# A change to a kernel

A Trainium2 kernel in Tile. Each change is traced through the code before it is run; then its result is given, and at the end why.

## The inputs

From the reference program:

~~~python
kernel_name = 'mk_prb_d1_jaxref_r4_eb16c9'
_drawn_inputs = setup_inputs
def setup_inputs(seed: int=0):
    np.random.seed(seed)
    _w = jnp.asarray
    def _L0_attn_setup():
        import jax, jax.numpy as jnp
        import numpy as np
        D_MODEL = 256
        STATE_DIM = 64
        BATCH = 4
        SEQ_LEN = 1024
        key = jax.random.key(seed)
        k_u, k_B, k_C = jax.random.split(key, 3)
        u = jax.random.normal(k_u, (BATCH, SEQ_LEN, D_MODEL), dtype=jnp.float32)
        log_lambda = jnp.linspace(2.94, 4.6, STATE_DIM, dtype=jnp.float32)
        B_w = jax.random.normal(k_B, (STATE_DIM, D_MODEL), dtype=jnp.float32) / np.sqrt(D_MODEL)
        C_w = jax.random.normal(k_C, (D_MODEL, STATE_DIM), dtype=jnp.float32) / np.sqrt(STATE_DIM)
        D = jnp.ones((D_MODEL,), dtype=jnp.float32)
        return {'u': u, 'log_lambda': log_lambda, 'B_w': B_w, 'C_w': C_w, 'D': D}
    _L0_attn_in = _L0_attn_setup()
    def _L0_ffn_setup():
        import jax, jax.numpy as jnp
        import numpy as np
        B, S, D, E, F = (4, 512, 256, 8, 1024)
        MIN_CAPACITY = 4
        def _make_waff():
            g = D // E
            scale = E / D
            w = np.zeros((E, D), np.float32)
            for i in range(E):
                w[i, i * g:(i + 1) * g] = scale
            return jnp.asarray(w)
        key = jax.random.key(seed)
        ks = jax.random.split(key, 6)
        inputs = jax.random.normal(ks[0], (B, S, D), dtype=jnp.float32)
        W1 = jax.random.normal(ks[1], (E, D, F), dtype=jnp.float32) * (1.0 / np.sqrt(D))
        b1 = jnp.zeros((E, F), dtype=jnp.float32)
        W2 = jax.random.normal(ks[2], (E, F, D), dtype=jnp.float32) * (1.0 / np.sqrt(F))
        b2 = jnp.zeros((E, D), dtype=jnp.float32)
        return {'inputs': inputs, 'waff': _make_waff(), 'W1': W1, 'b1': b1, 'W2': W2, 'b2': b2, 'affinity_threshold': jnp.float32(0.5)}
    _L0_ffn_in = _L0_ffn_setup()
    _d = {'L0_attn_u': _L0_attn_in['u'], 'L0_attn_log_lambda': _L0_attn_in['log_lambda'], 'L0_attn_B_w': _L0_attn_in['B_w'], 'L0_attn_C_w': _L0_attn_in['C_w'], 'L0_attn_D': _L0_attn_in['D'], 'L0_ffn_waff': _L0_ffn_in['waff'], 'L0_ffn_W1': _L0_ffn_in['W1'], 'L0_ffn_b1': _L0_ffn_in['b1'], 'L0_ffn_W2': _L0_ffn_in['W2'], 'L0_ffn_b2': _L0_ffn_in['b2'], 'L0_ffn_affinity_threshold': _L0_ffn_in['affinity_threshold']}
    _x0 = _d['L0_attn_u']
    _d['L0_attn_u'] = jax.random.normal(jax.random.fold_in(jax.random.key(seed), 1), (16, 512, 256), dtype=_x0.dtype)
    del _x0
    return _d
def setup_inputs(seed=0):
    import zlib
    import numpy as np
    out = dict(_drawn_inputs(seed))
    spreads = {'L0_attn_D': (1.0, 0.2), 'L0_ffn_b1': (0.0, 0.302), 'L0_ffn_b2': (0.0, 0.1)}
    factors = {}
    for name, (base, spread) in spreads.items():
        noise = np.random.default_rng([zlib.crc32(name.encode()), seed]).standard_normal(out[name].shape)
        drawn = base * np.exp(spread * noise) if base else spread * noise
        out[name] = jnp.asarray(drawn.astype(out[name].dtype))
    for name, factor in factors.items():
        out[name] = (out[name] * factor).astype(out[name].dtype)
    return out
~~~

## The kernel

This version passes the check below. Parts that the changes do not touch are left out, as marked.

~~~python
from contextlib import ExitStack
import concourse.bass as bass
import concourse.tile as tile
from concourse import mybir
from concourse._compat import with_exitstack
from concourse.masks import make_identity
F32 = mybir.dt.float32
BF16 = mybir.dt.bfloat16
I32 = mybir.dt.int32
AF = mybir.ActivationFunctionType
ALU = mybir.AluOpType
AX = mybir.AxisListType
P = 128
B, S, D = 16, 512, 256
NS = 64
NE = 8
NF = 1024
NC = S // P
NT = B * NC
NTOK = B * S
ND = D // P
NFC = NF // P
HB = B // 2
HT = NT // 2
HTOK = NTOK // 2
PAIR = 2 * P
NP1 = 9
NP2 = (NTOK - NP1 * PAIR) // PAIR
NSING = (NTOK - NP1 * PAIR + NE * (P - 1)) // P - 2 * NP2
NG2 = NP2 + NSING
NSELDOM = 2
NHI1 = 2 * NP1
NHI2 = 2 * NP2 + NSING
WROW = ND * NF + NFC * D + NFC
NST = 4
ROW = NST + D
FAR = 16384.0
BIG = 8192.0
LN_EPS = 1e-5
NPART = 4
NPROJ = ND * (NS + NE)
NCST = NPROJ + 1 + D
AFF_EPS = 1e-9
MIN_CAPACITY = 4.0
CH = 8
# ... lines 46 to 58 left out
):
    nc = tc.nc
    PSUM = bass.MemoryType.PSUM
    dram = ctx.enter_context(tc.tile_pool(name="dram", bufs=1, space=bass.MemoryType.DRAM))
    row_d = dram.tile([NTOK, ROW], F32, name="row_d")
    st_d = dram.tile([HTOK, NST], F32, name="st_d")
    z_d = dram.tile([NE, D], F32, name="z_d")
    x_rows = xp.rearrange("q p (k d) -> (q p k) d", d=D)
    const = ctx.enter_context(tc.tile_pool(name="const", bufs=1))
    wpool = ctx.enter_context(tc.tile_pool(name="wpool", bufs=3))
    xsp = ctx.enter_context(tc.tile_pool(name="xs", bufs=3))
    hid = ctx.enter_context(tc.tile_pool(name="hid", bufs=2))
    held = ctx.enter_context(tc.tile_pool(name="held", bufs=NP1))
    ps_x = ctx.enter_context(tc.tile_pool(name="ps_x", bufs=1, space=PSUM))
    ps_h = ctx.enter_context(tc.tile_pool(name="ps_h", bufs=2, space=PSUM))
    ps_o = ctx.enter_context(tc.tile_pool(name="ps_o", bufs=1, space=PSUM))
    ps_f = ctx.enter_context(tc.tile_pool(name="ps_f", bufs=1, space=PSUM))
    ps_m = ctx.enter_context(tc.tile_pool(name="ps_m", bufs=1, space=PSUM))
    front_pools = ExitStack()
    fcon = front_pools.enter_context(tc.tile_pool(name="fcon", bufs=1))
    ident = const.tile([P, P], F32, name="ident")
    make_identity(nc, ident)
    ones = const.tile([P, P], F32, name="ones")
    nc.gpsimd.memset(ones, 1.0)
    csts = fcon.tile([P, NPROJ + 1], F32, name="csts")
    wcat = csts[:, :NPROJ].rearrange("p (dc n) -> p dc n", dc=ND)
    cw_sb = fcon.tile([P, D], F32, name="cw_sb")
    d_sb = const.tile([P, D], F32, name="d_sb")
    lam = const.tile([P, 1], F32, name="lam")
    thr_sb = const.tile([P, 1], F32, name="thr_sb")
    b1_sb = const.tile([P, NE, NFC], F32, name="b1_sb")
    b2_sb = const.tile([NE, D], F32, name="b2_sb")
    nc.scalar.dma_start(out=csts, in_=cst[:, : NPROJ + 1])
    nc.scalar.dma_start(out=cw_sb, in_=cst[:, NPROJ + 1 :])
    def load_late():
        nc.sync.dma_start(out=d_sb, in_=dskip.partition_broadcast(P))
        nc.sync.dma_start(out=thr_sb, in_=thr.partition_broadcast(P))
        nc.sync.dma_start(out=b1_sb, in_=b1.rearrange("p (e c) -> p e c", e=NE))
        nc.sync.dma_start(out=b2_sb, in_=b2)
    def iota(pattern, name, mult=0, base=0, dt=F32):
        t = const.tile([P] + [n for _, n in pattern], dt, name=name)
        nc.gpsimd.iota(t, pattern, base=base, channel_multiplier=mult, allow_small_or_imprecise_dtypes=True)
        return t
    vals = const.tile([P, 2, HT, 2], BF16, name="vals")
# ... lines 103 to 105 left out
    v_f = const.tile([P, 1], F32, name="v_f")
# ... lines 107 to 110 left out
    vals6 = vals.rearrange("p h (c q s) k -> p h c q s k", c=NC, s=2)
    for hf in range(2):
        nc.vector.tensor_copy(vals6[:, hf, :, :, :, 0], u_i.unsqueeze(2).to_broadcast([P, NC, HB // 2, 2]))
        nc.vector.tensor_scalar(vals6[:, hf, :, :, :, 1], v_t[:, hf], v_f, None, ALU.add)
    nc.scalar.activation(lam, csts[:, NPROJ:], AF.Exp, scale=-1.0)
    nc.vector.tensor_scalar_add(lam, lam, 1.0)
    nc.vector.reciprocal(lam, lam)
    ones_s = const.tile([P, S], F32, name="ones_s")
    nc.vector.memset(ones_s, 1.0)
    lam_all = fcon.tile([P, S], F32, name="lam_all")
    nc.vector.tensor_scalar(lam_all, ones_s, lam, None, ALU.mult)
    proj = fcon.tile([P, ND, NS + 32], F32, name="proj")
    nc.vector.memset(proj, 0.0)
    wmean = fcon.tile([P, NS + NE], F32, name="wmean")
    wn = const.tile([P, NE], F32, name="wn")
    with tc.tile_pool(name="ps_w", bufs=1, space=PSUM) as ps_w:
        pw = ps_w.tile([P, 2, NS + NE], F32, name="pw")
        for dc in range(ND):
            nc.tensor.matmul(out=pw[:, 0, :], lhsT=ones, rhs=wcat[:, dc, :], start=(dc == 0), stop=(dc == ND - 1))
        nc.vector.tensor_scalar(wmean, pw[:, 0, :], -1.0 / D, None, ALU.mult)
        for dc in range(ND):
            nc.vector.tensor_add(proj[:, dc, 0 : NS + NE], wcat[:, dc, :], wmean)
        wsq = fcon.tile([P, ND, NE], F32, name="wsq")
        nc.vector.tensor_mul(wsq, wcat[:, :, NS:], wcat[:, :, NS:])
        for dc in range(ND):
            nc.tensor.matmul(out=pw[:, 1, :NE], lhsT=ones, rhs=wsq[:, dc, :], start=(dc == 0), stop=(dc == ND - 1))
        wss = const.tile([P, NE], F32, name="wss")
        nc.vector.tensor_copy(wss, pw[:, 1, :NE])
        wr = const.tile([P, NE], F32, name="wr")
        nc.scalar.activation(wn, wss, AF.Sqrt)
        nc.vector.tensor_scalar_max(wr, wn, 1e-30)
        nc.vector.reciprocal(wr, wr)
        nc.vector.tensor_mul(wr, wr, wss)
        nc.vector.tensor_add(wn, wn, wr)
        nc.vector.tensor_scalar_mul(wn, wn, 0.25 * D**0.5)
    iota_e = iota([[1, NE]], "iota_e", base=-NE)
    iota_g = iota([[1, NP2]], "iota_g")
    iota_lo = iota([[1, P]], "iota_lo", dt=BF16)
    iota_hi = iota([[1, NHI2]], "iota_hi", dt=BF16)
    ones_b = const.tile([P, P], BF16, name="ones_b")
    nc.vector.tensor_copy(ones_b, ones)
    tri = const.tile([P, P], BF16, name="tri")
    nc.gpsimd.affine_select(
        out=tri, in_=ones_b, compare_op=ALU.is_gt, fill=0.0, base=0, pattern=[[1, P]], channel_multiplier=-1
    )
    mvr = const.tile([P, B, NC, NST], F32, name="mvr")
    eps4 = const.tile([P, 1], F32, name="eps4")
    nc.vector.memset(eps4, 0.25 * LN_EPS)
    half = const.tile([P, 1], F32, name="half")
    nc.vector.memset(half, 0.5)
    one = const.tile([P, 1], F32, name="one")
    nc.vector.memset(one, 1.0)
    numr = const.tile([P, S], F32, name="numr")
    aff = const.tile([P, 2, NC, HB, NE], F32, name="aff")
    disp = const.tile([P, 2, HT, NE], BF16, name="disp")
    rank = const.tile([P, 2, NE, HT], F32, name="rank")
    base1 = const.tile([P, NE], F32, name="base1")
    lo1 = const.tile([P, NT, P], BF16, name="lo1")
    pt1 = const.tile([P, HT, 2, NHI1], BF16, name="pt1")
    lo = const.tile([P, 2, HT], F32, name="lo")
    n1 = const.tile([P, NE], F32, name="n1")
    p1 = const.tile([P, NE], F32, name="p1")
    inv1 = const.tile([P, NHI1], I32, name="inv1")
    out1 = const.tile([P, NHI1], I32, name="out1")
    inv_g = const.tile([P, NHI2], I32, name="inv_g")
    inv_s = const.tile([P, NHI2], I32, name="inv_s")
    gei1 = const.tile([P, NP1], I32, name="gei1")
    gei2 = const.tile([P, NG2], I32, name="gei2")
    singles = const.tile([P, 1], I32, name="singles")
    mslot1 = const.tile([P, NHI1], F32, name="mslot1")
    mslot2 = const.tile([P, NHI2], F32, name="mslot2")
    call = const.tile([P, D], F32, name="call")
    lead = [0.0]
    def pe(work):
        lead[0] += work
    def dve(work):
        lead[0] -= work
    NQ = B // 2
    known, nparts = {}, {}
    xts, x4s, burs, hTs, halfs, prss, rows_out = {}, {}, {}, {}, {}, {}, {}
    def load_x(q, x4=None):
        for h in range(2):
            t = x4[h] if x4 else fx.tile([P, NC, D], F32, name="x4", bufs=4)
            nc.sync.dma_start(out=t, in_=xp[q].rearrange("p (h c d) -> p h c d", h=2, c=NC)[:, h])
            x4s[q, h] = t
    def load_xt(q, xt2=None):
        xts[q] = xt2 or fx.tile([P, 2, ND, S], F32, name="xt2", bufs=2)
        nc.sync.dma_start(out=xts[q], in_=xt[q].rearrange("p (h dc s) -> p h dc s", h=2, dc=ND))
    def project(q, parts=(0, 1)):
        for part in parts:
            pb = (ps_m, ps_f)[part].tile([P, S], F32, name="pb", tag="mf"[part])
            pe(1.9)
            m = (32, NS)[part]
            cols = slice(0, NS) if part else slice(NS, NS + m)
            for dc in range(ND):
                for h in range(2):
                    nc.tensor.matmul(
                        out=pb[h * m : (h + 1) * m, :],
                        lhsT=proj[:, dc, cols],
                        rhs=xts[q][:, h, dc, :],
                        start=(dc == 0),
                        stop=(dc == ND - 1),
                    )
            if part:
                burs[q] = held.tile([P, S], F32, name="bur", tag="y")
                nc.scalar.copy(burs[q], pb)
                continue
            npart = nparts[q] = fin.tile([2 * m, S], F32, name="npart", bufs=3)
            nc.scalar.copy(npart, pb[: 2 * m, :])
            if q >= NQ // 2:
                for h in range(2):
                    k = 2 * q + h
                    nc.scalar.dma_start(out=numr[k * NE : (k + 1) * NE, :], in_=npart[h * m : h * m + NE, :])
    def products_of(q):
        if "pn" not in known:
            known["pn"] = [ps_h.tile([P, NC, HB // 2, NE], F32, name=f"pn{h}", tag="ph") for h in range(2)]
        for h in range(2):
            rows = slice(h * 32, h * 32 + NE)
            for c in range(NC):
                nc.tensor.transpose(
                    known["pn"][h][:, c, q, :], nparts[q][rows, c * P : (c + 1) * P], ident[rows, rows]
                )
    def moments(q, parts=(0, 1)):
        for h in parts:
            st = fin.tile([P, NC, 6], F32, name="st", bufs=2)
            for c in range(NC):
                nc.vector.bn_stats(out=st[:, c, :], in_=x4s[q, h][:, c, :])
            for c in range(NC):
                nc.vector.bn_aggr(out=mvr[:, 2 * q + h, c, 0:2], in_=st[:, c, :])
            dve(1.8)
    def roots(q):
        r0 = fin.tile([P, 2, NC], F32, name="r0", bufs=4)
        r2 = fin.tile([P, 2, NC], F32, name="r2", bufs=4)
        var = mvr[:, 2 * q : 2 * (q + 1), :, 1]
        nc.vector.tensor_scalar(r2, var, 0.25, 0.25 * LN_EPS, ALU.mult, ALU.add)
        sd = mvr[:, 2 * q : 2 * (q + 1), :, 3]
        if q >= NQ // 2:
            root = half.unsqueeze(1).to_broadcast([P, 2, NC])
            nc.gpsimd.tensor_tensor(r0, r2, root, ALU.pow)
            r3 = fin.tile([P, 2, NC], F32, name="r3", bufs=2)
            nc.gpsimd.tensor_scalar_max(r3, var, 1e-30)
            nc.gpsimd.tensor_tensor(sd, r3, root, ALU.pow)
        else:
            nc.scalar.activation(r0, var, AF.Sqrt, scale=0.25, bias=eps4)
            nc.scalar.activation(sd, var, AF.Sqrt)
        halfs[q] = r0, r2
    def inverses(q):
        r0, r2 = halfs[q]
        r1 = fin.tile([P, 2, NC], F32, name="r1", bufs=2)
        nc.vector.reciprocal(r1, r0)
        nc.vector.tensor_mul(r1, r1, r2)
        nc.vector.tensor_add(r1, r1, r0)
        nc.vector.reciprocal(mvr[:, 2 * q : 2 * (q + 1), :, 2], r1)
        if q < NQ // 2:
            nc.gpsimd.dma_start(
                out=st_d[2 * q * S : 2 * (q + 1) * S, :].rearrange("(p t) k -> p (t k)", p=P),
                in_=mvr[:, 2 * q : 2 * (q + 1), :, :].rearrange("p b c k -> p (b c k)"),
            )
    def scaled(q, bank=None, tag="f"):
        prs = (bank or ps_f).tile([P, NC, P], F32, name="prs", tag=tag)
        pe(1.1)
        for c in range(NC):
            for h in range(2):
                nc.tensor.matmul(
                    out=prs[h * NS : (h + 1) * NS, c, :],
                    lhsT=mvr[:, 2 * q + h, c, 2:3].to_broadcast([P, NS]),
                    rhs=ident,
                    start=True,
                    stop=True,
                )
        prss[q] = prs
    def recur(q):
        dve(2.4)
        nc.vector.tensor_mul(burs[q], burs[q], prss[q].rearrange("n c p -> n (c p)"))
        hT = hTs[q] = fin.tile([P, S], F32, name="hT", bufs=3)
        nc.vector.tensor_tensor_scan(
            out=hT, data0=lam_all, data1=burs[q], initial=0.0, op0=ALU.mult, op1=ALU.add
        )
    def outputs(q, parts=(0, 1)):
        hTc = hTs[q].rearrange("n (c p) -> n c p", c=NC)
        if 0 in parts:
            rows_out[q] = fin.tile([P, 2, NC, ROW], F32, name="yrow", bufs=2)
            nc.scalar.copy(rows_out[q][:, :, :, 0:NST], mvr[:, 2 * q : 2 * (q + 1), :, :])
        for c2 in parts:
            pe(1.5)
            py = [ps_y.tile([P, 2, D], F32, name=f"py{h}") for h in range(2)]
            for k in range(2):
                c = 2 * c2 + k
                for h in range(2):
                    rows = slice(h * NS, (h + 1) * NS)
                    nc.tensor.matmul(
                        out=py[h][:, k, :], lhsT=hTc[rows, c, :], rhs=cw_sb[rows, :], start=True, stop=True
                    )
            for h in range(2):
                nc.scalar.copy(rows_out[q][:, h, 2 * c2 : 2 * c2 + 2, NST:], py[h])
        if 1 in parts:
            nc.scalar.dma_start(
                out=row_d[2 * q * S : 2 * (q + 1) * S, :].rearrange("(p t) d -> p (t d)", p=P),
                in_=rows_out[q].rearrange("p h c d -> p (h c d)"),
            )
    def urgent():
        return tc.high_priority()
    def small(pool, name, n=NE):
        return pool.tile([P, n], F32, name=name)
    def shifted(pool, name, v, add, bits):
        i = pool.tile([P, NE], I32, name=f"{name}_i")
        r = small(pool, name)
        nc.vector.tensor_scalar(i, v, float(add), None, ALU.add)
        nc.vector.tensor_single_scalar(i, i, bits, ALU.logical_shift_right)
        nc.vector.tensor_copy(r, i)
        return r
    def summed(pool, name, v):
        r = small(pool, name)
        nc.vector.tensor_tensor_scan(
            out=r, data0=ones_s[:, :NE], data1=v, initial=0.0, op0=ALU.mult, op1=ALU.add
        )
        return r
    def ranks(hf, rt, banks, tags):
        shape = [P, NC, HB]
        full = [P, HT, NE]
        def stat(k):
            return mvr[:, hf * HB : (hf + 1) * HB, :, k].rearrange("p b c -> p c b")
        xi = rt.tile(shape, F32, name="xi")
        nc.vector.tensor_scalar_max(xi, stat(3), 1e-30)
        nc.vector.reciprocal(xi, xi)
        nc.vector.tensor_mul(xi, xi, stat(1))
        yield 0.8
        nc.vector.tensor_add(xi, xi, stat(3))
        nc.vector.tensor_mul(xi, xi, stat(2))
        den = rt.tile(full, F32, name="den", tag="den")
        nc.vector.tensor_tensor(
            den,
            xi.rearrange("p c b -> p (c b)").unsqueeze(2).to_broadcast(full),
            wn.unsqueeze(1).to_broadcast(full),
            ALU.mult,
        )
        nc.vector.tensor_scalar_add(den, den, AFF_EPS)
        yield 1.2
        nc.vector.reciprocal(den, den)
        yield 1.8
        nc.vector.tensor_tensor(
            den.rearrange("p (c b) e -> p c b e", c=NC),
            den.rearrange("p (c b) e -> p c b e", c=NC),
            stat(2).unsqueeze(3).to_broadcast([P, NC, HB, NE]),
            ALU.mult,
        )
        yield 0.5
        if hf:
            pn = banks[0].tile([P, NC, HB * NE], F32, name="pn", tag=tags[0])
            rows = slice(hf * HB * NE, (hf + 1) * HB * NE)
            numc = numr.rearrange("k (c p) -> k c p", c=NC)
            for c in range(NC):
                nc.tensor.transpose(pn[:, c, :], numc[rows, c, :], ident[rows, rows])
            yield None
        aff3 = aff[:, hf].rearrange("p c b e -> p (c b) e")
        if hf:
            nc.vector.tensor_tensor(aff3, den, pn.rearrange("p c (b e) -> p (c b) e", e=NE), ALU.mult)
        else:
            for h in range(2):
                nc.vector.tensor_tensor(
                    aff[:, hf].rearrange("p c (q h) e -> p c q h e", h=2)[:, :, :, h],
                    den.rearrange("p (c q h) e -> p c q h e", c=NC, h=2)[:, :, :, h],
                    known["pn"][h],
                    ALU.mult,
                )
        if hf:
            known["affinities"] = True
        best = rt.tile([P, HT], F32, name="best")
        bneg = rt.tile(full, F32, name="bneg", tag="bneg")
        nc.vector.tensor_reduce(best, aff3, AX.X, ALU.max)
        yield 1.0
        e_neg3 = iota_e.unsqueeze(1).to_broadcast(full)
        nc.vector.tensor_tensor(bneg, aff3, best.unsqueeze(2).to_broadcast(full), ALU.is_equal)
        nc.vector.tensor_mul(bneg, bneg, e_neg3)
        yield 1.0
        nc.vector.tensor_reduce(best, bneg, AX.X, ALU.min)
        nc.vector.tensor_tensor(disp[:, hf], best.unsqueeze(2).to_broadcast(full), e_neg3, ALU.is_equal)
        yield 1.0
        yield None
        by_e = disp[:, hf].rearrange("p t e -> p e t")
        pr = banks[1].tile([P, 2, NE, HT], F32, name="pp", tag=tags[1])
        nc.tensor.matmul(out=pr[:, 1], lhsT=ones_b, rhs=by_e, start=True, stop=True)
        nc.tensor.matmul(out=pr[:, 0], lhsT=tri, rhs=by_e, start=True, stop=True)
        yield None
        run = rt.tile([P, NE, HT], F32, name="run")
# ... lines 396 to 403 left out
        ex = rt.tile([P, NE, HT], F32, name="ex")
# ... lines 405 to 413 left out
    def experts_of(rt, tag, g_e, ge_i, ends):
        for g0, n, end in ends:
            ge = rt.tile([P, n, NE], F32, name=f"ge{tag}{g0}")
            nc.vector.tensor_tensor(
                ge,
                end.unsqueeze(1).to_broadcast([P, n, NE]),
                iota_g[:, :n].unsqueeze(2).to_broadcast([P, n, NE]),
                ALU.is_le,
            )
            nc.vector.tensor_reduce(g_e[:, g0 : g0 + n], ge, AX.X, ALU.add)
        nc.vector.tensor_scalar_min(ge_i, g_e, float(NE - 1))
    def halves(rt, tag, slot, n):
        s_i = rt.tile([P, n], I32, name=f"s_i{tag}")
        hi = rt.tile([P, n], F32, name=f"hi{tag}")
        nc.vector.tensor_copy(s_i, slot)
        nc.vector.tensor_single_scalar(s_i, s_i, 7, ALU.logical_shift_right)
        nc.vector.tensor_copy(hi, s_i)
        return hi
    def low_rows_act(hf, t0, n):
        rows = lo1[:, hf * HT + t0 : hf * HT + t0 + n, :]
        for t in range(n):
            nc.scalar.activation(rows[:, t, :], iota_lo, AF.Abs, scale=-1.0, bias=lo[:, hf, t0 + t : t0 + t + 1])
        nc.scalar.activation(rows, rows, AF.Relu, scale=-1.0, bias=one)
    def low_rows(hf, t0, n=CH):
        nc.vector.tensor_tensor(
            lo1[:, hf * HT + t0 : hf * HT + t0 + n, :],
            iota_lo.unsqueeze(1).to_broadcast([P, n, P]),
            lo[:, hf, t0 : t0 + n].unsqueeze(2).to_broadcast([P, n, P]),
            ALU.is_equal,
        )
    def tokens(rt, tag, row, row_i, n):
        k_i = rt.tile([P, n], I32, name=f"k_i{tag}")
        p_i = rt.tile([P, n], I32, name=f"p_i{tag}")
        k = rt.tile([P, n], F32, name=f"k{tag}")
        p = rt.tile([P, n], F32, name=f"p{tag}")
# ... lines 449 to 456 left out
    def first_routing(rt):
# ... lines 458 to 461 left out
        before = small(rt, "before")
# ... lines 463 to 475 left out
        slot = rt.tile(shape, F32, name="slot1")
        far = rt.tile(shape, F32, name="far1")
# ... lines 478 to 481 left out
        pos = rt.tile([P, HT], F32, name="pos1")
# ... lines 483 to 490 left out
        eq = rt.tile([P, HT, NHI1], BF16, name="eq1")
# ... lines 492 to 503 left out
        pv = ps_o.tile([P, 2, NHI1], F32, name="pv1", tag="po")
# ... lines 505 to 520 left out
    def second_routing(rt, pt2, ps):
# ... lines 522 to 575 left out
        pos = rt.tile([P, 2, HT], F32, name="pos2")
        for hf in range(2):
            shape = [P, NE, HT]
            def over(v):
                return v.unsqueeze(2).to_broadcast(shape)
            slot = rt.tile(shape, F32, name="slot2", tag="den")
            far = rt.tile(shape, F32, name="far2", tag="bneg")
# ... lines 583 to 601 left out
        pv = ps.tile([P, 2, NHI2], F32, name="pv2", tag="m")
        def numbers(t0):
            for t in range(t0, t0 + CH):
                nc.tensor.matmul(
                    out=pv.rearrange("p k h -> p (k h)"),
                    lhsT=lo1[:, t, :],
                    rhs=pt2[:, t].rearrange("p k h -> p (k h)"),
                    start=(t == 0),
                    stop=(t == NT - 1),
                )
        for t0 in range(0, NT, CH):
            ts = slice(t0, t0 + CH)
            eq = rt.tile([P, CH, NHI2], BF16, name="eq2", tag="mp", bufs=2)
# ... lines 615 to 648 left out
    def bias_shares(zp):
        gb = zp.tile([P, NE * (NFC * NE + 1)], F32, name="gb", bufs=1)
# ... lines 651 to 656 left out
        fold = zp.tile([P, NE], F32, name="fold", bufs=1)
        nc.vector.tensor_add(fold, ident[:, 0:NE], ident[:, 32 : 32 + NE])
        nc.vector.tensor_add(fold, fold, ident[:, 64 : 64 + NE])
        crow = zp.tile([P, D], F32, name="crow", bufs=1)
        nc.vector.memset(crow, 0.0)
        pz = ps_f.tile([P, 2, D], F32, name="pz", tag="f")
        w2 = {}
        def load_w2(i):
            w2[i] = zp.tile([P, 3, D], F32, name="w2s", bufs=3)
            m, end = 3 * i, min(3 * i + 3, NE * NFC)
            while m < end:
                e, c = divmod(m, NFC)
                n = min(end - m, NFC - c)
                k = ND * NF + c * D
                nc.sync.dma_start(
                    out=w2[i][:, m - 3 * i : m - 3 * i + n, :],
                    in_=w[e * P : (e + 1) * P, k : k + n * D].rearrange("p (c d) -> p c d", c=n),
                )
                m += n
        def products(i):
            for m in range(3 * i, min(3 * i + 3, NE * NFC)):
                j = m % 3
                nc.tensor.matmul(
                    out=pz[32 * j : 32 * j + NE, 0, :],
                    lhsT=gb[:, m * NE + 0 : (m + 1) * NE],
                    rhs=w2[i][:, j, :],
                    start=(m < 3),
                    stop=(m >= NE * NFC - 3),
                )
        def folded():
            for j in range(3):
                nc.scalar.copy(crow[32 * j : 32 * j + NE, :], pz[32 * j : 32 * j + NE, 0, :])
        def shares():
            pca = ps_f.tile([P, 2, D], F32, name="pca", tag="f")
            nc.tensor.matmul(out=pca[:, 0, :], lhsT=ones, rhs=crow, start=True, stop=False)
            nc.tensor.matmul(out=pca[:, 0, :], lhsT=ones[:NE, :], rhs=b2_sb, start=False, stop=True)
            nc.tensor.matmul(out=pca[:NE, 1, :], lhsT=fold, rhs=crow, start=True, stop=True)
            nc.scalar.copy(call, pca[:, 0, :])
            nc.scalar.copy(crow[:NE, :], pca[:NE, 1, :])
            nc.scalar.dma_start(out=z_d, in_=crow[:NE, :])
        return load_w2, products, folded, shares
    def behind(transfer, event):
        if event is not None:
            tc.add_manual_dep(
                transfer.ins,
                event.ins.name,
                mybir.DependencyInfo(mybir.DependencyClass.Sync, mybir.DependencyReason.DATA),
                reason="begun where the queues have room",
            )
    def gather(t, src, idx, event=None):
        begun = nc.gpsimd.indirect_dma_start(
            out=t, out_offset=None, in_=src, in_offset=bass.IndirectOffsetOnAxis(ap=idx, axis=0)
        )
        behind(begun, event)
    def expert(g, gei):
        return nc.sync.value_load(gei[0:1, g : g + 1], min_val=0, max_val=NE - 1)
    def weights(e):
        ws = wpool.tile([P, WROW], F32, name="ws", tag="ws")
        def part(k, event=None):
            cols = slice(k * WROW // NPART, (k + 1) * WROW // NPART)
            behind(nc.sync.dma_start(out=ws[:, cols], in_=w[bass.ds(e * P, P), cols]), event)
        return ws, part
    def bias_row(e):
        zb = fp.tile([P, D], F32, name="zb", bufs=3)
        nc.sync.dma_start(out=zb, in_=z_d[bass.ds(e, 1), :].to_broadcast([P, D]))
        return zb
    def turned(xn, n, px_pool, s0=0, into=None):
        if into is None:
            into = px_pool.tile([P, ND, PAIR], F32, name="px", tag="px"), hid.tile([P, ND, PAIR], F32, name="xsT")
        px, xsT = into
        for dc in range(ND):
            for s in range(s0, n):
                nc.tensor.transpose(px[:, dc, s * P : (s + 1) * P], xn[:, s, dc * P : (dc + 1) * P], ident)
        pe(0.35 * n)
        dve(0.1 + 0.3 * n)
        cols = slice(s0 * P, n * P)
        return into, nc.vector.tensor_copy(xsT[:, :, cols], px[:, :, cols])
    def hidden(ws, xsT, n, po_pool, between, second=None):
        parts_of = [slice(0, n * P)] if second is None else [slice(0, P), slice(P, 2 * P)]
        w1s = ws[:, : ND * NF]
        w2s = ws[:, ND * NF : ND * NF + NFC * D]
        b1s = ws[:, ND * NF + NFC * D :]
        hs = hid.tile([P, NFC, PAIR], F32, name="hs", tag="hs")
        for cols in parts_of:
            for c2 in range(NFC // 2):
                ph = ps_h.tile([P, 2, PAIR], F32, name="ph", tag="ph")
                for k in range(2):
                    c = 2 * c2 + k
                    for dc in range(ND):
                        nc.tensor.matmul(
                            out=ph[:, k, cols],
                            lhsT=w1s[:, dc * NF + c * P : dc * NF + (c + 1) * P],
                            rhs=xsT[:, dc, cols],
                            start=(dc == 0),
                            stop=(dc == ND - 1),
                        )
                for k in range(2):
                    c = 2 * c2 + k
                    event = nc.scalar.activation(hs[:, c, cols], ph[:, k, cols], AF.Gelu, bias=b1s[:, c : c + 1])
                if cols != parts_of[-1]:
                    if c2 == 1:
                        second()
                    continue
                pe(0.9 * n)
                between(c2, event)
                fill()
        po = po_pool.tile([P, 2, D], F32, name="po", tag="po")
        for s in range(n):
            for c in range(NFC):
                event = nc.tensor.matmul(
                    out=po[:, s, :],
                    lhsT=hs[:, c, s * P : (s + 1) * P],
                    rhs=w2s[:, c * D : (c + 1) * D],
                    start=(c == 0),
                    stop=(c == NFC - 1),
                )
            pe(3.6)
            between(NFC // 2 + s, event)
            fill()
        return po
    def rows_of(src_x, src_row, inv, k0, n, events, stats_only=False):
        if stats_only:
            xs = xsp.tile([P, 2, D], F32, name="xs")
            yr = xsp.tile([P, 2, NST], F32, name="st")
        else:
            xs = fp.tile([P, 2, D], F32, name="sums", bufs=7)
            yr = fp.tile([P, 2, ROW], F32, name="yr", bufs=4)
        def get(what, tiles=None):
            for s in range(n) if tiles is None else tiles:
                k = slice(k0 + s, k0 + s + 1)
                event = events[what] if s == 0 else None
                if what == 0:
                    gather(xs[:, s, :], src_x, inv[:, k], event)
                elif stats_only:
                    gather(yr[:, s, :], st_d, inv[:, k], event)
                else:
                    gather(yr[:, s, :], src_row, inv[:, k], event)
        return xs, yr, get
    def normal(xs, st, n, s0=0, xn=None):
        if xn is None:
            xn = xsp.tile([P, 2, D], F32, name="xn", bufs=2)
        dve(0.45 * n)
        for s in range(s0, n):
            event = nc.vector.tensor_scalar(
                xn[:, s, :], xs[:, s, :], st[:, s, 0:1], st[:, s, 2:3], ALU.subtract, ALU.mult
            )
        return xn, event
    def rests(xs, yr, xn, n):
        v = fp.tile([P, 2, D], F32, name="v", tag="v")
        dve(0.2 + 1.2 * n)
        def over(t):
            return t.unsqueeze(1).to_broadcast([P, n, D])
        r = xs[:, :n, :]
        nc.vector.tensor_add(r, r, yr[:, :n, NST:])
        nc.vector.tensor_tensor(v[:, :n, :], xn[:, :n, :], over(d_sb), ALU.mult)
        nc.vector.tensor_add(r, r, v[:, :n, :])
        nc.vector.tensor_tensor(r, r, over(call), ALU.add)
    def finish(zb, y, r, inv, mslot, k0, n, by_tile=False):
        v = fp.tile([P, 2, D], F32, name="w", tag="v")
        dve(0.1 + 0.8 * n)
        for s in range(n):
# ... lines 818 to 833 left out
            )
            tc.declare_no_dep(put.ins, group="rows", reason="a token has one slot, and so one writer")
            tc.add_to_no_dep_group("rows", put.ins)
    def capacity(mk):
        while "affinities" not in known:
            yield None
        affc = mk.tile([P, NC, P], F32, name="affc", tag="affc")
# ... lines 841 to 849 left out
        pa = ps_f.tile([P, S], F32, name="pa", tag="f")
        for c in range(NC):
            nc.tensor.transpose(pa[:, c * P : (c + 1) * P], affc[:, c, :], ident)
        row = known["row"] = mk.tile([P, S], F32, name="row")
# ... lines 854 to 856 left out
        pm = ps_f.tile([P, 1], F32, name="pm", tag="f")
# ... lines 858 to 867 left out
        cap_i = mk.tile([P, 1], I32, name="cap_i")
# ... lines 869 to 872 left out
        above = small(mk, "above", 1)
# ... lines 874 to 878 left out
    def capacity_mask(mk, pt2):
# ... lines 880 to 882 left out
        junk = mk.tile([P, S], F32, name="junk")
        cnt = mk.tile([P, 1], F32, name="cnt")
        plus = mk.tile([P, 1], F32, name="plus")
        sgn = mk.tile([P, 1], F32, name="sgn")
        kth = mk.tile([P, 1], F32, name="kth")
        tmp1 = mk.tile([P, 1], F32, name="tmp1")
# ... lines 889 to 897 left out
        srow = mk.tile([P, S], F32, name="srow", tag="srow")
        nc.vector.tensor_scalar(srow, row, sgn, None, ALU.mult)
        found = mk.tile([P, 1], I32, name="found")
        cand = mk.tile([P, 1], I32, name="cand")
        take = mk.tile([P, 1], I32, name="take")
# ... lines 903 to 912 left out
        least = mk.tile([P, 1], F32, name="least")
        nc.vector.tensor_mul(least, found.bitcast(F32), sgn)
        sel = mk.tile([P, S], F32, name="sel")
# ... lines 916 to 918 left out
        tie = mk.tile([P, S], F32, name="tie", tag="affc")
# ... lines 920 to 934 left out
        ps_s = ps_m.tile([P, S], F32, name="ps_s", tag="m")
# ... lines 936 to 939 left out
        own = mk.tile([P, 2, NC, HB * NE], F32, name="own", tag="srow")
# ... lines 941 to 947 left out
        mtok = mk.tile([P, NT], F32, name="mtok")
        nc.vector.tensor_reduce(mtok, own.rearrange("p h c (b e) -> p (h c b) e", e=NE), AX.X, ALU.add)
        yield 0.8
        for tag, pt, nt, nhi, mslot in (("1", pt1, HT, NHI1, mslot1), ("2", pt2, NT, NHI2, mslot2)):
            pk = ps_m.tile([P, nhi], F32, name=f"pk{tag}", tag="m")
            def held_back(t0, mp):
                for t in range(t0, t0 + CH):
                    nc.tensor.matmul(
                        out=pk, lhsT=lo1[:, t, :], rhs=mp[:, t - t0, :], start=(t == 0), stop=(t == nt - 1)
                    )
            mps = {}
            for t0 in range(0, nt, CH):
                ts = slice(t0, t0 + CH)
                mp = mps[t0] = mk.tile([P, CH, nhi], BF16, name="mp", tag="mp", bufs=2)
# ... lines 962 to 967 left out
            yield None
            held_back(nt - CH, mps[nt - CH])
            yield None
            nc.vector.tensor_single_scalar(mslot, pk, 0.0, ALU.is_gt)
            yield 0.2
    PE, DVE, ACT, POOL, SP = (e.engine for e in (nc.tensor, nc.vector, nc.scalar, nc.gpsimd, nc.sync))
    HQ = NQ // 2
    order = list(range(NP1))
    for g in range(NP2):
        order.append(NP1 + g)
        if g % 4 == 2 and g // 4 < NSING - NSELDOM:
            order.append(NP1 + NP2 + g // 4)
    steps = NP1 + NG2 - NSELDOM
    order += [NP1 + NP2 + k for k in range(NSING - NSELDOM, NSING)]
    assert len(order) == NP1 + NG2
    AHEAD = 3
    EARLY = 4
    wss, parts, rows, xns, xsTs, zbs, held_y = {}, {}, {}, {}, {}, {}, {}
    events = {}
    def span(i):
        g = order[i] - NP1
        return (2 * i, 2) if g < 0 else (2 * g, 2) if g < NP2 else (NP2 + g, 1)
    def gathered(i, what, event, tiles=None):
        if i >= steps:
            return
        if i not in rows:
            two = [None, None]
            if i < NP1:
                rows[i] = (*rows_of(x_rows, row_d[:HTOK, :], inv1, *span(i), two, stats_only=True), two)
            else:
                rows[i] = (*rows_of(x_rows, row_d, inv_g, *span(i), two), two)
        rows[i][3][what] = event
        rows[i][2](what, tiles)
    def normed(i):
        if i < steps:
            with urgent():
                xns[i], events[i, "xn"] = normal(*rows[i][:2], span(i)[1])
    def summed_up(i):
        if NP1 <= i < steps:
            rests(*rows[i][:2], xns[i], span(i)[1])
    def turn(i, pool):
        if i < steps:
            with urgent():
                (_, xsTs[i]), events[i, "xsT"] = turned(xns[i], span(i)[1], pool)
    def fetched(i, k=None, event=None):
        if i >= steps:
            return
        if not k:
            wss[i], parts[i] = weights(expert(i, gei1) if i < NP1 else expert(order[i] - NP1, gei2))
        for j in range(NPART) if k is None else (k,):
            parts[i](j, event)
    def keep(i, po):
        held_y[i] = held.tile([P, 2, D], F32, name="y", tag="y")
        nc.scalar.copy(held_y[i], po)
    dealt = []
    def fill():
        waiting = []
        while lead[0] > 0 and len(waiting) < len(dealt):
            for work in dealt:
                if work not in waiting:
                    break
            done = next(work, "end")
            if done == "end":
                dealt.remove(work)
            elif done is None:
                waiting.append(work)
            else:
                dve(done)
        lead[0] = min(lead[0], 0.0)
    def drained():
        while dealt:
            lead[0] = 1.0
            fill()
    front_x = ExitStack()
    with front_pools:
        fin = front_pools.enter_context(tc.tile_pool(name="fin", bufs=2))
        ps_y = front_pools.enter_context(tc.tile_pool(name="ps_y", bufs=1, space=PSUM))
        with tc.manual_schedule(engines={PE, DVE, ACT, POOL, SP}):
            fx = front_x.enter_context(tc.tile_pool(name="fx", bufs=2, side="right"))
            rt1 = front_x.enter_context(tc.tile_pool(name="rt1", bufs=1, side="right"))
            early = [wpool.tile([P, WROW], F32, name="early", tag="ws") for j in range(2)]
            x_late = wpool.tile([P, WROW], F32, name="x_late", tag="ws")
            def quarter(t, k):
                return t[:, k * NC * D : (k + 1) * NC * D].rearrange("p (c d) -> p c d", c=NC)
            n = 2 * ND * S
            for what, q in ((0, 0), (1, 0), (0, 1), (1, 1), (0, 2), (0, 3), (1, 2), (1, 3)):
                if what == 0:
                    load_x(q)
                else:
                    view = early[q // 2][:, q % 2 * n : (q % 2 + 1) * n]
                    load_xt(q, view.rearrange("p (h dc s) -> p h dc s", h=2, dc=ND))
            for q in range(HQ, HQ + 2):
                load_x(q)
                load_xt(q)
            xt_late = [hid.tile([P, 2, ND, S], F32, name="xt_late", tag="hs") for j in range(2)]
            load_x(HQ + 2, [quarter(x_late, k) for k in (0, 1)])
            load_xt(HQ + 2, xt_late[0])
            load_x(HQ + 3, [quarter(x_late, k) for k in (2, 3)])
            load_xt(HQ + 3, xt_late[1])
            moments(0)
            roots(0)
            project(0)
            moments(1)
            roots(1)
            inverses(0)
            project(1)
            products_of(0)
            inverses(1)
            moments(2)
            roots(2)
            products_of(1)
            scaled(0, ps_x, "px")
            moments(3)
            roots(3)
            inverses(2)
            inverses(3)
            project(2)
            project(3, (0,))
            products_of(2)
            products_of(3)
            project(3, (1,))
            routing = first_routing(rt1)
            for meanwhile in (
                lambda: None,
                lambda: (project(HQ), recur(0), outputs(0), project(HQ + 1)),
                lambda: None,
            ):
                while next(routing) is not None:
                    pass
                meanwhile()
            for _ in routing:
                pass
            fetched(0)
            for s in range(2):
                for what in range(2):
                    gathered(0, what, None, (s,))
            scaled(2, ps_h, "ph")
            scaled(3, ps_h, "ph")
            project(HQ + 2)
            scaled(1)
            recur(2)
            recur(3)
            xns[0], events[0, "xn"] = normal(*rows[0][:2], 1)
            first, events[0, "xsT"] = turned(xns[0], 1, ps_x)
            xsTs[0] = first[1]
            gathered(1, 0, events[0, "xn"])
            gathered(1, 1, events[0, "xsT"])
            fetched(1, None, events[0, "xsT"])
            def second_tile():
                normal(*rows[0][:2], 2, 1, xns[0])
                turned(xns[0], 2, None, 1, first)
                recur(1)
                moments(HQ)
                roots(HQ)
                moments(HQ + 1)
                normed(1)
            lead[0] = 0.0
            left_out = {
                (0, 0): [(1, 0)],
                (0, 1): [(1, 1)],
                (0, 2): [(2, 0)],
                (0, 3): [(2, 1)],
                (1, 0): [(3, 0)],
                (1, 1): [(3, 1)],
                (1, 2): [(4, None)],
                (1, 4): [(4, 0)],
                (1, 5): [(4, 1)],
                (2, 0): [(5, None)],
                (2, 2): [(5, 0)],
                (2, 3): [(5, 1)],
                (2, 4): [(6, None)],
                (3, 0): [(6, 0)],
                (3, 1): [(6, 1)],
                (3, 2): [(7, None)],
                (3, 4): [(7, 0)],
                (3, 5): [(7, 1)],
            }
            for i in range(EARLY):
                def between(stage, event):
                    if 0 < i and stage < NPART:
                        fetched(i + 2, stage, event)
                    if i == 0 and stage in (1, 3):
                        gathered(2, stage // 2, event)
                    if stage in ((4, 5) if i == 0 else (1, 3)):
                        gathered(i + AHEAD, int(stage in (3, 5)), event)
                    if stage == (3 if i == 0 else 1):
                        turn(i + 1, ps_x)
                    for q, part in left_out.get((i, stage), ()):
                        if part is None:
                            scaled(q)
                            recur(q)
                        else:
                            outputs(q, (part,))
                    if i == 0 and stage == 2:
                        roots(HQ + 1)
                    if i == 0 and stage == 5:
                        project(HQ + 3)
                po = hidden(wss[i], xsTs[i], 2, ps_o, between, None if i else second_tile)
                keep(i, po)
                if i == 0:
                    load_late()
                    moments(HQ + 2)
                    roots(HQ + 2)
                    moments(HQ + 3)
                    roots(HQ + 3)
                    normed(2)
                    for q in range(HQ, HQ + 4):
                        inverses(q)
                    fetched(2)
                    front_x.close()
                    mk = ctx.enter_context(tc.tile_pool(name="mk", bufs=1, side="right", reuse_waits="tile"))
                    pt2 = mk.tile([P, NT, 2, NHI2], BF16, name="pt2")
                    dealt += [capacity(mk), second_routing(mk, pt2, ps_m), capacity_mask(mk, pt2)]
                else:
                    normed(i + 2)
    with (
        tc.tile_pool(name="fp", bufs=2, reuse_waits="tile") as fp,
        tc.tile_pool(name="ps_x2", bufs=1, space=PSUM) as ps_x2,
        tc.tile_pool(name="ps_o2", bufs=1, space=PSUM) as ps_o2,
    ):
        pieces = (NE * NFC + 2) // 3
        NW = 6
        held_rows = {}
        held_turns = {}
        beside = [i for i in range(NP1 + 1, steps) if span(i)[1] == 2]
        for j in range(NP1):
            for turns in ((0, 1), (2,)) if j % 2 == 0 else ((0,), (1,), (2,)):
                held_turns[beside.pop(0)] = j, turns
        with tc.manual_schedule(engines={PE, DVE, POOL, SP}):
            load_w2, products, folded, shares = bias_shares(fp)
            for k in range(3):
                load_w2(k)
            for i in range(EARLY, steps):
                j, turns = held_turns.get(i, (0, ()))
                if i == NP1:
                    drained()
                if i >= NP1:
                    zbs[i] = bias_row(expert(order[i] - NP1, gei2))
                if 2 in turns:
                    zb1 = bias_row(expert(j, gei1))
                if i > NP1:
                    finish(zbs[i - 1], po, rows[i - 1][0], inv_s, mslot2, *span(i - 1))
                n = span(i)[1]
                def between(stage, event):
                    if stage < NPART:
                        fetched(i + 2, stage, event)
                    if stage == 1:
                        gathered(i + AHEAD, 0, event)
                        turn(i + 1, (ps_x, ps_x2)[i % 2])
                    if stage == 3:
                        gathered(i + AHEAD, 1, event)
                    for turn_of in turns:
                        if turn_of == 2 or stage != (4 if turns == (0, 1) and turn_of == 0 else 5):
                            continue
                        if turn_of == 0:
                            held_rows[j] = rows_of(x_rows, row_d, inv1, 2 * j, 2, [event, event])
                        held_rows[j][2](turn_of)
                    k = stage - 2 + NW * (i - EARLY)
                    if 0 <= k < pieces:
                        products(k)
                        pe(0.6)
                        if k + 3 < pieces:
                            load_w2(k + 3)
                    if k == pieces - 1:
                        folded()
                    if k == pieces + 2:
                        shares()
                po = hidden(wss[i], xsTs[i], n, (ps_o, ps_o2)[i % 2], between)
                if i < NP1:
                    keep(i, po)
                normed(i + 2)
                if i + 1 == NP1:
                    summed_up(NP1)
                elif i == NP1:
                    summed_up(NP1 + 1)
                    summed_up(NP1 + 2)
                elif i > NP1:
                    summed_up(i + 2)
                if 2 in turns:
                    xs, yr = held_rows[j][:2]
                    xn = normal(xs, yr, 2)[0]
                    rests(xs, yr, xn, 2)
                    finish(zb1, held_y[j], xs, out1, mslot1, 2 * j, 2)
            finish(zbs[steps - 1], po, rows[steps - 1][0], inv_s, mslot2, *span(steps - 1), by_tile=True)
            used = nc.values_load(singles[0:1, 0:1], min_val=0, max_val=NSING)
            with tc.If(used > NSING - NSELDOM):
                for i in range(steps, NP1 + NG2):
                    g = order[i] - NP1
                    xs, yr, get = rows_of(x_rows, row_d, inv_g, *span(i), [None, None])
                    get(0)
                    get(1)
                    ws, part = weights(expert(g, gei2))
                    for k in range(NPART):
                        part(k)
                    zb = bias_row(expert(g, gei2))
                    xn = normal(xs, yr, 1)[0]
                    rests(xs, yr, xn, 1)
                    po = hidden(ws, turned(xn, 1, ps_x)[0][1], 1, ps_o, lambda stage, event: None)
                    finish(zb, po, xs, inv_s, mslot2, *span(i))
def kernel(**inputs):
    import concourse.bacc as _bacc
    import numpy as _np
    from concourse.bass_utils import run_bass_kernel_spmd as _run
    def flat(name):
        return _np.asarray(inputs[name])
# ... lines 1273 to 1276 left out
    given = {
        "xp": u.reshape(B // 2, 2, NC, P, D).transpose(0, 3, 1, 2, 4).reshape(B // 2, P, 2 * NC * D),
        "xt": u.reshape(B // 2, 2, S, ND, P).transpose(0, 4, 1, 3, 2).reshape(B // 2, P, 2 * ND * S),
        "cst": _np.concatenate(
            [
# ... lines 1282 to 1285 left out
                _np.tile(flat("L0_attn_log_lambda"), 2).reshape(P, 1),
                _np.tile(flat("L0_attn_C_w").T, (2, 1)),
# ... lines 1288 to 1298 left out
    for name, a in given.items():
        a = _np.ascontiguousarray(a)
        arrays[f"in_{name}_dram"] = a
        args.append(
            nc.dram_tensor(f"in_{name}_dram", a.shape, mybir.dt.from_np(a.dtype), kind="ExternalInput").ap()
        )
    out = nc.dram_tensor("out_0_dram", (NTOK, D), F32, kind="ExternalOutput").ap()
# ... lines 1306 to 1310 left out
~~~

## The check

Each version is built for the chip and then run in the instruction-level simulator with its race detector on. The run must end, and the outputs must be finite and agree with the reference within bounds. A version can fail by a data race, a semaphore race, a deadlock, NaN or inf, wrong values, a read of memory that it has not written, or a refusal by the build. The simulator fills memory that was never written with NaN and refuses most reads of bytes that still belong to an earlier tile. Tile gives a tile its slot at its first write; tiles of one tag take their slots in the order in which the code first writes them, while other ready work may be reordered; a deadlock over slots is found when the kernel is built. The race detector takes semaphore waits and drains, with what follows from them, as order. Queue order serves between TensorE's matmuls and transposes, except in the row-tile case below; on another engine it does not order a compute instruction's write after an earlier compute instruction's read, whatever the distance. It also counts as data races, when nothing orders them, two engines on one PSUM bank and 32-partition quadrant, reads included; two matmuls from different row tiles of one tiling mode into one bank and quadrant; and two Pool instructions in which different Q7 cores both read or both write the same 16 partitions, the cores being counted from each operand's start partition. A wait on an engine's compute instruction covers its earlier compute instructions. Most reads of SBUF or PSUM bytes last written under another tensor's name are refused, padding included.

## Change 1, to the kernel above

~~~diff
--- before.py
+++ after.py
@@ -1072,11 +1072,12 @@
             inverses(0)
             project(1)
             products_of(0)
-            inverses(1)
             moments(2)
             roots(2)
+            inverses(1)
             products_of(1)
             scaled(0, ps_x, "px")
+            scaled(1, ps_y, "py0")
             moments(3)
             roots(3)
             inverses(2)
@@ -1089,7 +1090,7 @@
             routing = first_routing(rt1)
             for meanwhile in (
                 lambda: None,
-                lambda: (project(HQ), recur(0), outputs(0), project(HQ + 1)),
+                lambda: (project(HQ), recur(0), project(HQ + 1)),
                 lambda: None,
             ):
                 while next(routing) is not None:
@@ -1103,20 +1104,19 @@
                     gathered(0, what, None, (s,))
             scaled(2, ps_h, "ph")
             scaled(3, ps_h, "ph")
-            project(HQ + 2)
-            scaled(1)
+            recur(1)
+            outputs(0)
             recur(2)
-            recur(3)
             xns[0], events[0, "xn"] = normal(*rows[0][:2], 1)
             first, events[0, "xsT"] = turned(xns[0], 1, ps_x)
             xsTs[0] = first[1]
+            recur(3)
             gathered(1, 0, events[0, "xn"])
             gathered(1, 1, events[0, "xsT"])
             fetched(1, None, events[0, "xsT"])
             def second_tile():
                 normal(*rows[0][:2], 2, 1, xns[0])
                 turned(xns[0], 2, None, 1, first)
-                recur(1)
                 moments(HQ)
                 roots(HQ)
                 moments(HQ + 1)
@@ -1160,8 +1160,8 @@
                             outputs(q, (part,))
                     if i == 0 and stage == 2:
                         roots(HQ + 1)
-                    if i == 0 and stage == 5:
-                        project(HQ + 3)
+                    if i == 0 and stage in (4, 5):
+                        project(HQ - 2 + stage)
                 po = hidden(wss[i], xsTs[i], 2, ps_o, between, None if i else second_tile)
                 keep(i, po)
                 if i == 0:
~~~

### Trace

1. The hunks:
   - Hunk 1: `inverses(1)` moves behind `roots(2)`. `scaled(1, ps_y, "py0")` is added, so prs[1] moves from the `ps_f` bank (tag f) to a `ps_y` bank.
   - Hunk 2: `outputs(0)` leaves the routing interlude.
   - Hunk 3: `project(HQ + 2)` and the old `scaled(1)` leave. `recur(1)` and `outputs(0)` come before `recur(2)`, and `recur(3)` goes behind `turned`. `recur(1)` leaves `second_tile`. Touched: hT (3 slots), yrow (2), py0/py1.
   - Hunk 4: `project(HQ - 2 + stage)` at stages 4 and 5 of i = 0. Touched: `xts[6]`, `xts[7]`, pb tags m and f, npart, and bur from `held`.

2. Does `scaled(1)` read written statistics? Its `lhsT=mvr[:, 2 * q + h, c, 2:3]` comes from `nc.vector.reciprocal(mvr[...], r1)` in `inverses(1)`, which still precedes it. r0 and r2 have `bufs=4`; roots 0, 1 and 2 take three slots before `inverses(1)`, so none is recycled early. The tracked dependency orders PE after DVE.

3. Does py0 fit and free in time? [P, NC, P] F32 is 2048 bytes and [P, 2, D] F32 is also 2048, one bank each. The fixed pools hold 1+2+1+1+1 = 6 banks and `ps_y` holds py0 and py1, which makes 8. This takes the unnamed tag of `name=f"py{h}"` to be that name; both py tiles are live together at `bufs=1`, so they cannot share one tag. Between `scaled(1)` and `recur(1)` no other py0 tile is first written, because `outputs(0)` now follows `recur(1)`. The multiply `burs[q], prss[q]` releases the bank before the py matmuls.

4. Are all partitions of prs[1] written? h = 0 writes 0-63 and h = 1 writes 64-127, for c = 0..3 at 128 columns each. The full 2 KiB is covered, and every matmul has `start=True`.

5. Can hT run out? The first writes are q = 0, 1, 2, 3. The fourth, `recur(3)`, needs hT[0], whose last readers are the matmuls of `outputs(0)`, earlier in code. Those need py0, freed by `recur(1)`, which is earlier on DVE. The `turned` copy ahead of `recur(3)` waits only for transposes that precede hidden(0) on PE. No cycle arises here.

6. Do the delayed projections hit the right inputs? Stage 4 gives HQ+2 = 6 and stage 5 gives HQ+3 = 7. bur tiles 0..7 take eight of the nine `held` slots and y[0] takes the ninth; that is fine.

7. What holds `xts[6]` meanwhile? `xt_late = [hid.tile([P, 2, ND, S], F32, name="xt_late", tag="hs") for j in range(2)]`, and `hid` has `bufs=2`. Each is 8192 bytes. Both are first written by `load_xt(HQ + 2, xt_late[0])` and `load_xt(HQ + 3, xt_late[1])`, so both hs slots are occupied from then on. Their readers are the matmuls of `project(6)` and `project(7)`.

8. Who asks for tag hs next? `hs = hid.tile([P, NFC, PAIR], F32, name="hs", tag="hs")` in `hidden`, first written for i = 0 by `nc.scalar.activation(hs[:, c, cols], ph[:, k, cols], AF.Gelu, ...)`. It is the third tile of the tag, so it needs xt_late[0] or xt_late[1] released. Before the change, `project(HQ + 2)` stood ahead of hidden(0) and released the first; the stage-5 `project(HQ + 3)` released the second before hidden(1). That count fits the two slots exactly.

9. After the change, hidden(0) by hand:
   - With `second_tile`, the first pass has cols 0:128 and c2 = 0..3. c2 = 0 and 1 fill two ph banks, and c2 = 2 needs the activations of c2 = 0.
   - Those activations write hs and wait for an xt_late release.
   - Stages 0..3 come from the second pass. Stage 4 is `between(NFC // 2 + s, event)` with s = 0, after eight po matmuls with `lhsT=hs[:, c, ...]`.
   - So `project(6)` follows, in the manual PE order, matmuls that need hs. `project(7)` is later still.
   - The cycle: activation on hs → slot release → project(6) matmuls → earlier PE matmuls on ph and hs → activation.

10. Could reordering break it? This block is under `tc.manual_schedule(engines={PE, DVE, ACT, POOL, SP})`, so PE and ACT keep code order. `xsT` goes by its own name and gives no hs slot back. No other line frees an xt_late tile.

11. Remaining places: `outputs(1, (0,))` at stage 0 finds hT[1] from the earlier `recur(1)`. `row_d` readers start at i = 3 with `st_d` only, and the full rows come later. Parts of `first_routing` and `ranks` are left out; the cycle does not need them.

12. Weighed up: the py0 reuse is ordered by `recur(1)`. The hs cycle is certain on every schedule and is met when slots are assigned, before any value is computed. The forecast is a deadlock over the two hs slots.

Verdict before the run: it deadlocks (chance of passing: 3 in 100).

### Result

The version deadlocked.

~~~text
DeadlockException: Deadlock detected!
Tile ph_815 (needed by I-816, InstMatmult from kernel.py::746) is waiting for a slot of tag 'ph' (without tag= or offset=, a tile's tag is its name) of pool 'ps_h' (bufs=2); all of that tag's slots are held by ph_751, ph_758.
Tile hs_750 (needed by I-756, InstActivation from kernel.py::755) is waiting for a slot of tag 'hs' (without tag= or offset=, a tile's tag is its name) of pool 'hid' (bufs=2); all of that tag's slots are held by xt_late_247, xt_late_248.
Tile ws_1074 (needed by I-1075, InstDMACopy from kernel.py::717) is waiting for a slot of tag 'ws' (without tag= or offset=, a tile's tag is its name) of pool 'wpool' (bufs=3); all of that tag's slots are held by ws_650, ws_745, x_late_214.
If the tiles on a line above must be live at the same time, raise bufs= for their tag or give some of them another tag.
  line 1306, in kernel: with tile.TileContext(nc) as tc:
~~~

## Trying a fix

Step 9 found this: hs_750 waits for xt_late_247 and xt_late_248, and delaying `project(HQ + 2)` to stage 4 keeps both. ph_816's tile ph_815 waits behind that activation; ws_1074 waits for x_late_214, read after `hidden(0)`. One projection must precede `hidden(0)`.

~~~diff
--- before.py
+++ after.py
@@ -1115,4 +1115,5 @@
             gathered(1, 1, events[0, "xsT"])
             fetched(1, None, events[0, "xsT"])
+            project(HQ + 2)
             def second_tile():
                 normal(*rows[0][:2], 2, 1, xns[0])
@@ -1161,6 +1162,6 @@
                     if i == 0 and stage == 2:
                         roots(HQ + 1)
-                    if i == 0 and stage in (4, 5):
-                        project(HQ - 2 + stage)
+                    if i == 0 and stage == 5:
+                        project(HQ + 3)
                 po = hidden(wss[i], xsTs[i], 2, ps_o, between, None if i else second_tile)
                 keep(i, po)
~~~

The projection now releases the first xt_late slot before the first Gelu, and stage 5 releases the second before `hidden(1)`. Its m and f banks are free by then. The eight bur tiles and y[0] fill nine held slots as before. The remaining risk is an ordering fault in the moved py0, hT or statistics work that the deadlock hid; `recur(1)` and `outputs(0)` appear to order those reuses, so passing is likely. Chance of passing: 87 in 100.

The patched version passed the check.

The run confirms that the early `project(HQ + 2)` cures the deadlock; it was not run on a chip. The delay of that projection to stage 4 is given up; the other hunks were not tested alone. In the try, "ph_816's tile ph_815" should be I-816's tile. "must precede" is too strong: by the code, a projection inside `second_tile`, ahead of the third `ph` tile's matmuls, would also free the slot.

## Why change 1 failed

The deciding rule is that a third tile of a two-slot tag waits until the last use of an earlier tile has run. It comes from the pool line and the build's message. Before the change, `project(HQ + 2)` stood ahead of `hidden` of i = 0 and freed a slot for the first write of `hs`, while `project(HQ + 3)` at stage 5 freed the other slot.

On a chip. The build stops while the instructions are being ordered, so no program exists and nothing reaches a chip.

The trace in hindsight. Steps 8 and 9 decided it, and the message and the passing run bear them out. The message also settles the assumption of step 3 that an untagged tile's tag is its name.

Step 11 is false in "`row_d` readers start at i = 3 with `st_d` only". `st_d` is a tensor of its own, read from `gathered(0, ...)` on, through `stats_only=True` for every i below `NP1` = 9. `row_d` is first gathered for i = 9, issued during `hidden` of i = 6. This did not touch the finding. The same step names left-out parts of `first_routing` and `ranks`, but the cycle does not rest on them. No second fault showed in the patched version, which keeps the `py0` reuse of step 3 and the `hT` order of step 5.

To carry over. When the last use of a tile is moved later in a manually ordered kernel, check which tiles share its tag. If no other slot of the tag is free, check whether an instruction ahead of the moved one in its engine's order waits, directly or through others, for the slot that this use frees.
